# A change to a kernel

A Trainium2 kernel in Tile for eight cores. Each change is traced through the code before it is run; then its result is given, and at the end why.

## The inputs

From the reference program:

~~~python
kernel_name = 'mk_early_fusion_d1_tok_img768_r4_2cabc1'
~~~

The reference program's inputs, by name, type and shape, before any split over the cores:

~~~text
x: bfloat16 [8, 3, 96, 96]
txt: bfloat16 [8, 512, 192]
L0_tok_W: bfloat16 [192, 768]
L0_tok_b: bfloat16 [192]
L0_attn_Wq: bfloat16 [192, 192]
L0_attn_Wk: bfloat16 [192, 192]
L0_attn_Wv: bfloat16 [192, 192]
L0_attn_Wo: bfloat16 [192, 192]
L0_attn_gammas: bfloat16 [3]
L0_attn_gn_weight: bfloat16 [192]
L0_attn_gn_bias: bfloat16 [192]
L0_ffn_router_w: bfloat16 [16, 192]
L0_ffn_w1: bfloat16 [192, 3072]
L0_ffn_w2: bfloat16 [3072, 192]
~~~

## The kernel

This version passes the check below.

~~~python
import numpy as np
import ml_dtypes
from concourse import bass, mybir
from concourse.libnrt import get_dma_mask_from_physical, logical_to_physical_core_id, PhysicalAddress
BF = mybir.dt.bfloat16
F32 = mybir.dt.float32
AF = mybir.ActivationFunctionType
OP = mybir.AluOpType
AX = mybir.AxisListType
L = 548
NB = 5
D = 192
NW = 24
NP = 36
EPS = 1e-5
CA = 384
PS = bass.MemoryType.PSUM
def input_shard_spec():
    ax = ("core_a", "core_b", "hbm")
    return {"x": (ax, None, None, None), "txt": (ax, None, None)}
def _expert(w):
    return w if w < 8 else 8 + (w - 8) // 2
def kernel(tc, ins, outs):
    nc = tc.nc
    V, S, G, T, SP = nc.vector, nc.scalar, nc.gpsimd, nc.tensor, nc.sync
    out = outs[0]
    x = ins["x"]
    with (
        tc.tile_pool(name="const", bufs=1) as cp,
        tc.tile_pool(name="sb", bufs=3) as sb,
        tc.tile_pool(name="sbT", bufs=8) as sbT,
        tc.tile_pool(name="psS", bufs=3, space=PS) as psS,
        tc.tile_pool(name="psT", bufs=2, space=PS) as psT,
        tc.tile_pool(name="psO", bufs=1, space=PS) as psO,
        tc.tile_pool(name="psY", bufs=1, space=PS) as psY,
        tc.tile_pool(name="psX", bufs=1, space=PS) as psX,
    ):
        def bank(pool, dt=F32):
            return pool.tile([128, 512 if dt == F32 else 1024], dt, name="bank")
        ntmp = [0]
        def tmp(dt=F32):
            ntmp[0] += 1
            return bank((psO, psY)[ntmp[0] % 2], dt)
        def order(inst, prev):
            tc.add_manual_dep(inst.ins, prev.ins.name,
                              mybir.DependencyInfo(mybir.DependencyClass.NoSync, mybir.DependencyReason.DATA),
                              reason="order")
        ident = cp.tile([128, 128], BF, name="ident")
        h = cp.tile([128, NB, D], BF, name="h")
        wqk = cp.tile([128, 3, D], BF, name="wqk")
        wst = cp.tile([96, 2, 2, D], BF, name="wst")
        wtok = cp.tile([96, 2, 768], BF, name="wtok")
        patch = cp.tile([128, 768], BF, name="patch")
        patchT = cp.tile([128, 6, 128], BF, name="patchT")
        bb = cp.tile([NP, D], BF, name="bb")
        gam = cp.tile([128, 3], BF, name="gam")
        gnp = cp.tile([96, 2, 2], BF, name="gnp")
        rw = cp.tile([16, D], BF, name="rw")
        w1 = cp.tile([96, 2, 3072], BF, name="w1")
        w2 = cp.tile([128, NW, D], BF, name="w2")
        dist = cp.tile([128, L], F32, name="dist")
        dec = cp.tile([128, 3, L], F32, name="dec")
        sel = cp.tile([96, 2, 2, 96], BF, name="sel")
        vmask = cp.tile([128, 4, 128], BF, name="vmask")
        vone = cp.tile([128, 3 * 65], F32, name="vone")
        hd = lambda t: (96 * t + np.arange(96)) // 64
        sel_np = np.zeros((96, 2, 2, 96), np.float32)
        for t in range(2):
            for u in range(2):
                sel_np[:, t, u, :] = hd(t)[:, None] == hd(u)[None, :]
        vm_np = np.zeros((128, 4, 128), np.float32)
        for b in range(4):
            for i in range(5):
                if b < i:
                    vm_np[:, b, 36 + i] = 1.0
        vo_np = np.zeros((128, 3, 65), np.float32)
        vo_np[0:36, :, 64] = 1.0
        sel_d = nc.inline_tensor(sel_np.reshape(96, -1).astype(ml_dtypes.bfloat16), name="sel_c")
        vm_d = nc.inline_tensor(vm_np.reshape(128, -1).astype(ml_dtypes.bfloat16), name="vm_c")
        vo_d = nc.inline_tensor(vo_np.reshape(128, -1), name="vo_c")
        def wload(eng, k, name):
            eng.dma_start(out=wst[:, k, :, :], in_=ins[name][:, :].rearrange("(z p) d -> p z d", p=96))
        def xload(eng, i, c):
            eng.dma_start(out=patch[6 * i:6 * i + 6, 256 * c:256 * c + 256].rearrange("j (r q) -> j r q", r=16),
                          in_=x[0, c, 16 * i:16 * i + 16, :].rearrange("r (j q) -> j r q", q=16))
        S.preload_act_table_set("natural_log_exp_and_others")
        SP.dma_start(out=h[:, 0:4, :], in_=ins["txt"][0, :, :].rearrange("(p s) d -> p s d", s=4))
        SP.dma_start(out=wqk[:, 0, :], in_=ins["L0_attn_Wq"][0:128, :])
        SP.dma_start(out=wqk[:, 1, :], in_=ins["L0_attn_Wk"][0:128, :])
        SP.dma_start(out=wqk[0:64, 2, :], in_=ins["L0_attn_Wq"][128:192, :])
        SP.dma_start(out=wqk[64:128, 2, :], in_=ins["L0_attn_Wk"][128:192, :])
        wload(SP, 0, "L0_attn_Wv")
        S.dma_start(out=wtok[:], in_=ins["L0_tok_W"][:, :].rearrange("(z p) d -> p z d", p=96))
        G.memset(ident[:], 1.0)
        G.affine_select(out=ident[:], in_=ident[:], pattern=[[-1, 128]], compare_op=OP.is_equal,
                        fill=0.0, base=0, channel_multiplier=1)
        G.dma_start(out=gam[:], in_=ins["L0_attn_gammas"][:].partition_broadcast(128))
        G.iota(dist[:], pattern=[[1, L]], base=0, channel_multiplier=-1, allow_small_or_imprecise_dtypes=True)
        V.memset(patch[:], 0.0)
        V.memset(h[:, 4, :], 0.0)
        for n, (i, c) in enumerate([(i, c) for i in range(6) for c in range(3)]):
            xload(G if n % 5 in (1, 3) else SP, i, c)
        SP.dma_start(out=vmask[:].rearrange("p b c -> p (b c)"), in_=vm_d[:, :])
        SP.dma_start(out=bb[:], in_=ins["L0_tok_b"][:].partition_broadcast(NP))
        SP.dma_start(out=vone[:], in_=vo_d[:, :])
        wload(SP, 1, "L0_attn_Wo")
        SP.dma_start(out=rw[:], in_=ins["L0_ffn_router_w"][:, :])
        SP.dma_start(out=gnp[:, 0, :], in_=ins["L0_attn_gn_weight"][:].rearrange("(t p) -> p t", p=96))
        SP.dma_start(out=gnp[:, 1, :], in_=ins["L0_attn_gn_bias"][:].rearrange("(t p) -> p t", p=96))
        SP.dma_start(out=sel[:].rearrange("p a b c -> p (a b c)"), in_=sel_d[:, :])
        SP.dma_start(out=w1[:], in_=ins["L0_ffn_w1"][:, :].rearrange("(t p) w -> p t w", p=96))
        SP.dma_start(out=w2[:, 0:8, :], in_=ins["L0_ffn_w2"][0:1024, :].rearrange("(b p) d -> p b d", p=128))
        SP.dma_start(out=w2[:, 8:24, :].rearrange("p (b s) d -> p b s d", s=2),
                     in_=ins["L0_ffn_w2"][1024:3072, :].rearrange("(b p s) d -> p b s d", p=128, s=2))
        wT = cp.tile([96, 2, 576], BF, name="wT")
        woT = cp.tile([96, 2, D], BF, name="woT")
        rwT = cp.tile([96, 2, 16], BF, name="rwT")
        wtokT = cp.tile([128, 6, D], BF, name="wtokT")
        xn = cp.tile([128, NB, D], BF, name="xn")
        xnT = cp.tile([96, 2, 640], BF, name="xnT")
        qp = [cp.tile([128, 640], BF, name=f"qp{k}") for k in range(3)]
        kA = cp.tile([128, L], BF, name="kA")
        kB = cp.tile([128, L], BF, name="kB")
        va = cp.tile([128, NB, 3, 65], BF, name="va")
        wvp = cp.tile([96, 2, 3, 65], BF, name="wvp")
        lng = cp.tile([128, 3], F32, name="lng")
        epsb = cp.tile([128, 1], F32, name="epsb")
        onesm = cp.tile([128, 2], BF, name="onesm")
        oT = cp.tile([97, 2, 640], BF, name="oT")
        V.memset(epsb[:], EPS)
        V.memset(qp[0][64:128, :], 0.0)
        V.memset(qp[1][0:64, :], 0.0)
        V.memset(qp[2][0:64, :], 0.0)
        V.memset(qp[0][0:64, L:640], 0.0)
        V.memset(qp[1][64:128, L:640], 0.0)
        V.memset(qp[2][64:128, L:640], 0.0)
        V.memset(xnT[:, :, L:640], 0.0)
        G.memset(va[:, 0:4, :, 64:65], 1.0)
        G.memset(patchT[:], 0.0)
        G.memset(wvp[:, :, :, 64:65], 0.0)
        G.memset(onesm[:], 1.0)
        G.memset(onesm[:, 1:2], 0.0)
        G.memset(onesm[0:NP, 1:2], 1.0)
        wd = [L - 128 * i for i in range(NB)]
        sd = [cp.tile([128, 3, wd[i] + 5], F32, name=f"sd{i}") for i in range(NB)]
        pw = [128 * (4 - i) + 128 for i in range(NB)]
        P = [cp.tile([128, 3, pw[i]], BF, name=f"P{i}") for i in range(NB)]
        for i in (3, 2, 1, 0, 4):
            G.memset(sd[i][:, :, wd[i]:wd[i] + 5], -1e30)
            if i:
                G.memset(sd[i][:, :, wd[i] + i:wd[i] + i + 1], 0.0)
            G.memset(P[i][:, :, wd[i] + 5:pw[i]], 0.0)
        st = cp.tile([128, NB, 6], F32, name="st")
        mv = cp.tile([128, NB, 2], F32, name="mv")
        rs = cp.tile([128, NB], F32, name="rs")
        def ln_stats(src, blocks, st, mv, rs):
            for b in blocks:
                V.bn_stats(out=st[:, b, :], in_=src(b))
                V.bn_aggr(out=mv[:, b, :], in_=st[:, b, :])
            b0, b1 = blocks[0], blocks[-1] + 1
            S.activation(out=rs[:, b0:b1], in_=mv[:, b0:b1, 1], func=AF.Ln, bias=epsb[:, 0:1])
            return S.activation(out=rs[:, b0:b1], in_=rs[:, b0:b1], func=AF.Exp, scale=-0.5)
        def ln_apply(eng, src, dst, b, mv, rs):
            return eng.tensor_scalar(out=dst[:, b, :], in0=src(b), scalar1=mv[:, b, 0:1], scalar2=rs[:, b:b + 1],
                              op0=OP.subtract, op1=OP.mult)
        hb = lambda b: h[:, b, :]
        rexp = ln_stats(hb, [0, 1, 2, 3], st, mv, rs)
        for t in range(2):
            pt = bank(psS, BF)
            for k in range(3):
                T.transpose(out=pt[0:96, 128 * k:128 * k + 128], in_=wqk[:, k, 96 * t:96 * t + 96], identity=ident[:])
            S.copy(out=wT[:, t, 0:384], in_=pt[0:96, 0:384])
        pt = tmp(BF)
        for t in range(2):
            for z in range(2):
                T.transpose(out=pt[0:96, 192 * t + 96 * z:192 * t + 96 * z + 96], in_=wst[:, 0, z, 96 * t:96 * t + 96],
                            identity=ident[0:96, 0:96])
        wvev = S.copy(out=wT[:, :, 384:576], in_=pt[0:96, 0:384].rearrange("d (t c) -> d t c", t=2))
        for b in range(4):
            lapply = ln_apply(V, hb, xn, b, mv, rs)
        for t in range(2):
            pt = bank(psT, BF)
            for b in range(4):
                xtr = T.transpose(out=pt[0:96, 128 * b:128 * b + 128], in_=xn[:, b, 96 * t:96 * t + 96], identity=ident[:])
            last_x = (V.tensor_copy if t else S.copy)(out=xnT[:, t, NP:L].rearrange("d (p s) -> d s p", s=4),
                                                      in_=pt[0:96, 0:512].rearrange("d (s p) -> d s p", s=4))
            if t == 0:
                xev = last_x
        for z in range(2):
            pt = tmp(BF)
            for k in range(3):
                for t in range(2):
                    order(T.transpose(out=pt[:, 192 * k + 96 * t:192 * k + 96 * t + 96],
                                      in_=wtok[:, t, 128 * (3 * z + k):128 * (3 * z + k) + 128],
                                      identity=ident[0:96, 0:96]), xtr)
            order(V.tensor_copy(out=wtokT[:, 3 * z:3 * z + 3, :], in_=pt[:, 0:576].rearrange("p (k d) -> p k d", k=3)), last_x)
        order(V.tensor_scalar(out=lng[:], in0=gam[:], scalar1=1e-18, scalar2=None, op0=OP.max), lapply)
        order(S.activation(out=lng[:], in_=lng[:], func=AF.Ln), wvev)
        for hh in range(3):
            order(S.activation(out=dec[:, hh, :], in_=dist[:], func=AF.Exp, scale=lng[:, hh:hh + 1]), xev)
        G.affine_select(out=dec[:, :, 0:128], in_=dec[:, :, 0:128], pattern=[[0, 3], [1, 128]], compare_op=OP.is_ge,
                        fill=0.0, base=0, channel_multiplier=-1)
        def qk(c0, c1):
            n = c1 - c0
            for g in range(3):
                pq = bank(psS) if n > 64 else tmp()
                for t in range(2):
                    T.matmul(out=pq[:, 0:n], lhsT=wT[:, t, 128 * g:128 * g + 128], rhs=xnT[:, t, c0:c1], start=t == 0, stop=t == 1)
                if g == 0:
                    V.tensor_scalar(out=qp[0][0:64, c0:c1], in0=pq[0:64, 0:n], scalar1=0.125, scalar2=None, op0=OP.mult)
                    V.tensor_scalar(out=qp[1][64:128, c0:c1], in0=pq[64:128, 0:n], scalar1=0.125, scalar2=None, op0=OP.mult)
                elif g == 1:
                    S.copy(out=kA[:, c0:c1], in_=pq[:, 0:n])
                else:
                    S.copy(out=kB[:, c0:c1], in_=pq[:, 0:n])
                    S.mul(out=qp[2][64:128, c0:c1], in_=pq[0:64, 0:n], mul=0.125)
        def vblk(b):
            pv = tmp()
            for t in range(2):
                T.matmul(out=pv[:, 0:D], lhsT=xnT[:, t, 128 * b:128 * b + 128], rhs=wT[:, t, 384:576], start=t == 0, stop=t == 1)
            (V.tensor_copy if b % 2 else S.copy)(out=va[:, b, :, 0:64], in_=pv[:, 0:D].rearrange("p (h e) -> p h e", h=3))
        qk(NP, L)
        for b in (3, 2, 1):
            vblk(b)
        for t in range(2):
            G.tensor_copy(out=wvp[:, t, :, 0:64], in_=wT[:, t, 384:576].rearrange("p (h e) -> p h e", h=3))
        G.memset(oT[96:97, 1, :], 1.0)
        px = bank(psX)
        pt = bank(psT, BF)
        for k in range(6):
            T.transpose(out=pt[:, 128 * k:128 * k + 128], in_=patch[:, 128 * k:128 * k + 128], identity=ident[:])
        V.tensor_copy(out=patchT[:, :, 0:NP], in_=pt[:, 0:768].rearrange("p (k c) -> p k c", k=6)[:, :, 0:NP])
        pe = tmp()
        for k in range(6):
            T.matmul(out=pe[:, 0:D], lhsT=patchT[:, k, :], rhs=wtokT[:, k, :], start=k == 0, stop=k == 5)
        V.tensor_tensor(out=h[0:NP, 4, :], in0=pe[0:NP, 0:D], in1=bb[:], op=OP.add)
        ln_stats(hb, [4], st, mv, rs)
        ln_apply(V, hb, xn, 4, mv, rs)
        pt = tmp(BF)
        for t in range(2):
            T.transpose(out=pt[0:96, 128 * t:128 * t + 128], in_=xn[:, 4, 96 * t:96 * t + 96], identity=ident[:])
        S.copy(out=xnT[:, :, 0:NP], in_=pt[0:96, 0:256].rearrange("d (t c) -> d t c", t=2)[:, :, 0:NP])
        vblk(0)
        pv = tmp()
        for b in range(4):
            T.matmul(out=pv[:, 0:195], lhsT=vmask[:, b, :], rhs=va[:, b, :, :].rearrange("p h e -> p (h e)"),
                     start=b == 0, stop=False)
        for t in range(2):
            T.matmul(out=pv[:, 0:195], lhsT=xnT[:, t, 512:640], rhs=wvp[:, t, :, :].rearrange("p h e -> p (h e)"),
                     start=False, stop=t == 1)
        V.tensor_tensor(out=va[:, 4, :, :].rearrange("p h e -> p (h e)"), in0=pv[:, 0:195], in1=vone[:], op=OP.add)
        qk(0, NP)
        pt = tmp(BF)
        for t in range(2):
            for z in range(2):
                T.transpose(out=pt[0:96, 192 * t + 96 * z:192 * t + 96 * z + 96],
                            in_=wst[:, 1, z, 96 * t:96 * t + 96], identity=ident[0:96, 0:96])
        S.copy(out=woT[:], in_=pt[0:96, 0:384].rearrange("d (t c) -> d t c", t=2))
        pt = tmp(BF)
        for t in range(2):
            T.transpose(out=pt[0:96, 16 * t:16 * t + 16], in_=rw[:, 96 * t:96 * t + 96], identity=ident[0:16, 0:16])
        S.copy(out=rwT[:], in_=pt[0:96, 0:32].rearrange("d (t c) -> d t c", t=2))
        units = [(i, hh) for i in (3, 2, 1, 0, 4) for hh in range(3)]
        nms, pTs, pos = {}, {}, {}
        def stage_a(i, hh):
            w = wd[i]
            c0 = 128 * i
            if hh == 0:
                nms[i] = cp.tile([128, 4], F32, name=f"nm{i}")
            nm = nms[i]
            kk = kB if hh == 2 else kA
            parts = [(0, w)] if w <= 512 else [(0, 274), (274, w)]
            init = 0.0 if i else -3.0e38
            for z, (a0, a1) in enumerate(parts):
                sp_ = bank(psS)
                T.matmul(out=sp_[:, 0:a1 - a0], lhsT=qp[hh][:, c0:c0 + 128], rhs=kk[:, c0 + a0:c0 + a1], start=True, stop=True)
                k = hh if z == len(parts) - 1 else 3
                V.tensor_tensor_reduce(out=sd[i][:, hh, a0:a1], in0=sp_[:, 0:a1 - a0], in1=dec[:, hh, a0:a1], scale=1.0,
                                       scalar=init, op0=OP.mult, op1=OP.max, accum_out=nm[:, k:k + 1])
                init = nm[:, 3:4]
            V.tensor_scalar(out=nm[:, hh:hh + 1], in0=nm[:, hh:hh + 1], scalar1=-1.0, scalar2=None, op0=OP.mult)
            S.activation(out=P[i][:, hh, 0:w + 5], in_=sd[i][:, hh, :], func=AF.Exp, bias=nm[:, hh:hh + 1])
        def stage_b(i, hh):
            nj = NB - i
            pt = bank(psT, BF)
            for j in range(nj):
                T.transpose(out=pt[:, 128 * j:128 * j + 128], in_=P[i][:, hh, 128 * j:128 * j + 128], identity=ident[:])
            pT = sbT.tile([128, 640], BF, name="pT")
            (V.tensor_copy if hh == 1 else S.copy)(out=pT[:, 0:128 * nj], in_=pt[:, 0:128 * nj])
            pTs[i, hh] = pT
        def stage_c(i, hh):
            nj = NB - i
            if hh == 0:
                pos[i] = bank(psO)[:, 0:195].rearrange("p (h e) -> p h e", h=3)
            pov, pT = pos[i], pTs[i, hh]
            for j in range(nj):
                T.matmul(out=pov[:, hh, :], lhsT=pT[:, 128 * j:128 * j + 128], rhs=va[:, i + j, hh, :], start=j == 0, stop=j == nj - 1)
            if hh < 2:
                return
            c0 = 128 * i
            rc = sb.tile([128, 3], F32, name="rc")
            V.reciprocal(out=rc[:], in_=pov[:, :, 64])
            ob = sb.tile([128, D], BF, name="ob")
            V.tensor_tensor(out=ob[:].rearrange("p (h e) -> p h e", h=3), in0=pov[:, :, 0:64],
                            in1=rc[:].unsqueeze(2).broadcast_to([128, 3, 64]), op=OP.mult)
            oq = sb.tile([128, D], BF, name="oq")
            G.tensor_tensor(out=oq[:], in0=ob[:], in1=ob[:], op=OP.mult)
            ot = bank(psY, BF)[0:96, 0:256]
            for t in range(2):
                T.transpose(out=ot[:, 128 * t:128 * t + 128], in_=ob[:, 96 * t:96 * t + 96], identity=ident[:])
            S.copy(out=oT[0:96, :, c0:c0 + 128], in_=ot.rearrange("d (t c) -> d t c", t=2))
            mc = 1 if i == 4 else 0
            for k, src in enumerate((ob, oq)):
                for t in range(2):
                    T.matmul(out=px[0:96, 2 * t + k:2 * t + k + 1], lhsT=src[:, 96 * t:96 * t + 96], rhs=onesm[:, mc:mc + 1],
                             start=(i, k, t) == (units[0][0], 0, 0), stop=i == units[-1][0], skip_group_check=True)
        LOOK = 6
        for u in units[:LOOK]:
            stage_a(*u)
        for n, u in enumerate(units):
            if n + LOOK < len(units):
                stage_a(*units[n + LOOK])
            stage_b(*u)
            if n:
                stage_c(*units[n - 1])
        stage_c(*units[-1])
        xn2 = cp.tile([128, NB, D], BF, name="xn2")
        xn2T = cp.tile([96, 2, 640], BF, name="xn2T")
        gsum = cp.tile([96, 2, 2], BF, name="gsum")
        m2 = cp.tile([96, 2], F32, name="m2")
        ga = cp.tile([96, 2], F32, name="ga")
        gv = cp.tile([96, 2], F32, name="gv")
        gc = cp.tile([96, 2], BF, name="gc")
        woS = cp.tile([97, 2, D], BF, name="woS")
        st2 = cp.tile([128, NB, 6], F32, name="st2")
        mv2 = cp.tile([128, NB, 2], F32, name="mv2")
        rs2 = cp.tile([128, NB], F32, name="rs2")
        nmr = cp.tile([128, NB], F32, name="nmr")
        acb = [bank(psS) for _ in range(3)]
        place = {0: (0, 0), 1: (0, 1), 2: (1, 0), 3: (2, 0), 4: (2, 1)}
        acc = {b: acb[k][:, 256 * u:256 * u + D] for b, (k, u) in place.items()}
        for b in range(NB):
            T.matmul(out=acc[b], lhsT=ident[:], rhs=h[:, b, :], start=place[b][1] == 0, stop=False, skip_group_check=True)
        V.tensor_copy(out=gsum[:].rearrange("p t k -> p (t k)"), in_=px[0:96, 0:4])
        pgv = px[0:96, 32:36].rearrange("p (u k) -> p u k", u=2)
        for u in range(2):
            for t in range(2):
                T.matmul(out=pgv[:, u, :], lhsT=sel[:, t, u, :], rhs=gsum[:, t, :], start=t == 0, stop=t == 1)
        RN = 1.0 / (64.0 * L)
        S.activation(out=m2[:], in_=pgv[:, :, 0], func=AF.Square, scale=RN)
        V.scalar_tensor_tensor(out=gv[:], in0=pgv[:, :, 1], scalar=RN, in1=m2[:], op0=OP.mult, op1=OP.subtract)
        V.tensor_scalar(out=gv[:], in0=gv[:], scalar1=0.0, scalar2=EPS, op0=OP.max, op1=OP.add)
        S.activation(out=gv[:], in_=gv[:], func=AF.Ln)
        S.activation(out=gv[:], in_=gv[:], func=AF.Exp, scale=-0.5)
        V.tensor_tensor(out=ga[:], in0=gv[:], in1=gnp[:, 0, :], op=OP.mult)
        V.scalar_tensor_tensor(out=m2[:], in0=pgv[:, :, 0], scalar=RN, in1=ga[:], op0=OP.mult, op1=OP.mult)
        V.tensor_tensor(out=gc[:], in0=gnp[:, 1, :], in1=m2[:], op=OP.subtract)
        V.tensor_scalar(out=woS[0:96, 0, :], in0=woT[:, 0, :], scalar1=ga[:, 0:1], scalar2=None, op0=OP.mult)
        S.mul(out=woS[0:96, 1, :], in_=woT[:, 1, :], mul=ga[:, 1:2])
        pr = px[:, 320:512]
        for t in range(2):
            T.matmul(out=pr, lhsT=gc[:, t:t + 1].broadcast_to([96, 128]), rhs=woT[:, t, :], start=t == 0, stop=t == 1)
        S.copy(out=woS[96:97, 1, :], in_=pr[96:97, :])
        def ocol(t, b):
            r = oT[0:96 + t, t, :]
            return r[:, 0:128] if b == 4 else r[:, NP:L].rearrange("d (p s) -> d s p", s=4)[:, b, :]
        def wo_ln(blocks, after):
            b0, nb1 = blocks[0], blocks[-1] + 1
            for t in range(2):
                for b in blocks:
                    m = T.matmul(out=acc[b], lhsT=ocol(t, b), rhs=woS[0:96 + t, t, :], start=False, stop=t == 1, skip_group_check=True)
                    if after:
                        order(m, after[0])
            for b in blocks:
                i = V.bn_stats(out=st2[:, b, :], in_=acc[b])
                if after:
                    order(i, after[1])
            for b in blocks:
                agg = V.bn_aggr(out=mv2[:, b, :], in_=st2[:, b, :])
            S.activation(out=rs2[:, b0:nb1], in_=mv2[:, b0:nb1, 1], func=AF.Ln, bias=epsb[:, 0:1])
            e = S.activation(out=rs2[:, b0:nb1], in_=rs2[:, b0:nb1], func=AF.Exp, scale=-0.5)
            return m, agg, e
        def norm_t(blocks, act):
            b0, nb1 = blocks[0], blocks[-1] + 1
            for b in blocks:
                if b in act:
                    V.scalar_tensor_tensor(out=nmr[:, b:b + 1], in0=mv2[:, b, 0:1], scalar=-1.0, in1=rs2[:, b:b + 1], op0=OP.mult, op1=OP.mult)
            for b in blocks:
                if b in act:
                    S.activation(out=xn2[:, b, :], in_=acc[b], func=AF.Identity, bias=nmr[:, b:b + 1], scale=rs2[:, b:b + 1])
                else:
                    ln_apply(V, lambda b: acc[b], xn2, b, mv2, rs2)
                pt = bank(psT, BF)
                for t in range(2):
                    T.transpose(out=pt[0:96, 128 * t:128 * t + 128], in_=xn2[:, b, 96 * t:96 * t + 96], identity=ident[:])
                (V.tensor_copy if b == 1 else S.copy)(out=xn2T[:, :, 128 * b:128 * b + 128],
                                                      in_=pt[0:96, 0:256].rearrange("d (t c) -> d t c", t=2))
        def router(blocks, comb, cscr, ps):
            nb = len(blocks)
            b0 = blocks[0]
            lgb = bank(ps)
            lg = lgb[:, 0:16 * nb].rearrange("p (b e) -> p b e", b=nb)
            for k, b in enumerate(blocks):
                for t in range(2):
                    T.matmul(out=lg[:, k, :], lhsT=xn2T[:, t, 128 * b:128 * b + 128], rhs=rwT[:, t, :], start=t == 0, stop=t == 1)
            m8 = cp.tile([128, nb, 8], F32, name=f"m8{b0}")
            th = cp.tile([128, nb, 16], F32, name=f"th{b0}")
            dn = cp.tile([128, nb, 16], F32, name=f"dn{b0}")
            mr = cp.tile([128, nb, 16], F32, name=f"mr{b0}")
            cb = cp.tile([128, 128], BF, name=f"cb{b0}")
            sm = cp.tile([128, nb], F32, name=f"sm{b0}")
            G.memset(cb[:], 0.0)
            for k in range(nb):
                V.max(out=m8[:, k, :], in_=lg[:, k, :])
            V.tensor_tensor(out=th[:], in0=lg, in1=m8[:, :, 0:1].broadcast_to([128, nb, 16]), op=OP.subtract)
            order(S.activation(out=th[:], in_=th[:], func=AF.Tanh, scale=0.5), gtab)
            for k in range(nb):
                V.match_replace(out=mr[:, k, :], in_to_replace=m8[:, k, :], in_values=lg[:, k, :], imm_value=-3.0e38)
            V.tensor_tensor(out=mr[:], in0=mr[:], in1=lg, op=OP.is_lt)
            V.tensor_scalar(out=dn[:], in0=th[:], scalar1=-1.0, scalar2=1.0, op0=OP.mult, op1=OP.add)
            V.reciprocal(out=dn[:], in_=dn[:])
            V.scalar_tensor_tensor(out=mr[:], in0=th[:], scalar=1.0, in1=mr[:], op0=OP.add, op1=OP.mult)
            V.tensor_tensor(out=mr[:], in0=mr[:], in1=dn[:], op=OP.mult)
            V.reduce_sum(out=sm[:], in_=mr[:], axis=AX.X)
            V.reciprocal(out=sm[:], in_=sm[:])
            V.tensor_tensor(out=cb[:, 0:16 * nb].rearrange("p (b e) -> p b e", b=nb), in0=mr[:],
                            in1=sm[:].unsqueeze(2).broadcast_to([128, nb, 16]), op=OP.mult)
            pc = bank(ps, BF)
            T.transpose(out=pc[:, 0:128], in_=cb[:], identity=ident[:])
            cT = cp.tile([48, 128], BF, name=f"cT{b0}")
            V.tensor_copy(out=cT[0:16 * nb, :], in_=pc[0:16 * nb, 0:128])
            for k in range(nb):
                (SP, S)[k % 2].dma_start(out=cscr[:, 128 * k:128 * k + 128], in_=cT[16 * k:16 * k + 16, :])
            for z in range(2):
                SP.dma_start(out=comb[:, 8 * z:8 * z + 8, :], in_=cscr[8 * z:8 * z + 8, :].partition_broadcast(128))
        combA = cp.tile([128, 16, CA], BF, name="combA")
        combB = cp.tile([128, 16, 256], BF, name="combB")
        A, B = [0, 1, 2], [3, 4]
        ia = wo_ln(A, None)
        ib = wo_ln(B, ia)
        gtab = S.preload_act_table_set("gelu_apprx_tanh_and_others")
        order(gtab, ib[2])
        norm_t(A, (2,))
        norm_t(B, (4,))
        router(A, combA, nc.dram_tensor("cscrA", [16, CA], BF), psO)
        router(B, combB, nc.dram_tensor("cscrB", [16, 256], BF), psY)
        osb = cp.tile([128, NB, D], BF, name="osb")
        hT = [cp.tile([128, 640], BF, name=f"hT{w}") for w in range(NW)]
        for w in range(NW):
            G.memset(hT[w][:, L:640], 0.0)
        phpool = (psT, psX, psT, psO, psY)
        nph = [0]
        def up(w, c0, c1, comb):
            n = c1 - c0
            ph = bank(phpool[nph[0] % 5])
            nph[0] += 1
            if w < 8:
                lt = lambda t: w1[:, t, 128 * w:128 * w + 128]
            else:
                e, s = (w - 8) // 2, (w - 8) % 2
                lt = lambda t: w1[:, t, 1024 + 256 * e:1280 + 256 * e].rearrange("p (q s) -> p q s", s=2)[:, :, s]
            for t in range(2):
                T.matmul(out=ph[:, 0:n], lhsT=lt(t), rhs=xn2T[:, t, c0:c1], start=t == 0, stop=t == 1)
            gi = S.activation(out=hT[w][:, c0:c1], in_=ph[:, 0:n], func=AF.Gelu_apprx_tanh)
            if c0 == 0:
                order(gi, gtab)
            V.tensor_tensor(out=hT[w][:, c0:c1], in0=hT[w][:, c0:c1], in1=comb[:, _expert(w), 0:n], op=OP.mult)
        def down(w, blocks):
            for b in blocks:
                T.matmul(out=acc[b], lhsT=hT[w][:, 128 * b:128 * b + 128], rhs=w2[:, w, :],
                         start=False, stop=w == NW - 1, skip_group_check=True)
        for w in range(NW):
            up(w, 0, CA, combA)
        for w in range(NW):
            up(w, CA, L, combB)
            down(w, (0, 1))
        V.tensor_copy(out=osb[:, 0:2, :], in_=acb[0][:].rearrange("p (u c) -> p u c", u=2)[:, :, 0:D])
        for b in (2, 3, 4):
            for w in range(NW):
                down(w, (b,))
            (S.copy if b == 2 else V.tensor_copy)(out=osb[:, b, :], in_=acc[b])
        pieces = [(0, 2), (2, 3), (3, 4), (4, 5)]
        ev = [cp.tile([128, 8, (b1 - b0) * D], BF, name=f"ev{b0}") for b0, b1 in pieces]
        txto = out[:, NP:L, :].rearrange("r (p s) d -> p r s d", s=4)
        pato = out[:, 0:NP, :].rearrange("r p d -> p r d")
        with tc.collective(replica_groups=[list(range(8))], shared_outs=[e[:] for e in ev], sems=len(pieces)) as cc:
            for arm in tc.SwitchCoreId([mybir.EngineType.Pool, mybir.EngineType.SP], n=128):
                rank = arm.logical % 8
                phys = [logical_to_physical_core_id(arm.logical - rank + r, arm.node_id_4) for r in range(8)]
                if rank:
                    pa = PhysicalAddress.from_phys(phys[0], node_id=arm.node_id_4)
                    mask = get_dma_mask_from_physical(phys[rank], phys[0])
                    for k, (b0, b1) in enumerate(pieces):
                        n = NP if b0 == 4 else 128
                        cc.remote_dma(ev[k][0:n, rank, :], osb[0:n, b0:b1, :].rearrange("p s d -> p (s d)"),
                                      remote_sem=cc.sems[k], pid=pa.pnc, routing_id=pa.rid, dma_engine_mask=mask)
                else:
                    cc.wait_entry_barrier(synchronizes=[e[:] for e in ev])
                    tot = sum(bin(get_dma_mask_from_physical(phys[r], phys[0])).count("1") for r in range(1, 8))
                    for k, (b0, b1) in enumerate(pieces):
                        if b0 < 4:
                            own, dst = txto[:, 0, b0:b1, :], txto[:, 1:8, b0:b1, :]
                            src, osrc = ev[k][:, 1:8, :].rearrange("p r (s d) -> p r s d", d=D), osb[:, b0:b1, :]
                        else:
                            own, dst, src, osrc = pato[:, 0, :], pato[:, 1:8, :], ev[k][0:NP, 1:8, :], osb[0:NP, 4, :]
                        SP.dma_start(out=own, in_=osrc)
                        cc.wait_inc(cc.sems[k], tot, acquire=[ev[k][:]])
                        SP.dma_start(out=dst, in_=src)
~~~

## The check

Each version is built for the chip and then run in the instruction-level simulator with its race detector on. The run must end, and the outputs must be finite and agree with the reference within bounds. A version can fail by a data race, a semaphore race, a deadlock, NaN or inf, wrong values, a read of memory that it has not written, or a refusal by the build. The simulator fills memory that was never written with NaN and refuses most reads of bytes that still belong to an earlier tile. Tile gives a tile its slot at its first write; tiles of one tag take their slots in the order in which the code first writes them, while other ready work may be reordered; a deadlock over slots is found when the kernel is built. The race detector takes semaphore waits and drains, with what follows from them, as order. Queue order serves between TensorE's matmuls and transposes, except in the row-tile case below; on another engine it does not order a compute instruction's write after an earlier compute instruction's read, whatever the distance. It also counts as data races, when nothing orders them, two engines on one PSUM bank and 32-partition quadrant, reads included; two matmuls from different row tiles of one tiling mode into one bank and quadrant; and two Pool instructions in which different Q7 cores both read or both write the same 16 partitions, the cores being counted from each operand's start partition. A wait on an engine's compute instruction covers its earlier compute instructions. Most reads of SBUF or PSUM bytes last written under another tensor's name are refused, padding included.

## Change 1, to the kernel above

~~~diff
--- before.py
+++ after.py
@@ -1,3 +1,4 @@
+import dataclasses
 import numpy as np
 import ml_dtypes
 from concourse import bass, mybir
@@ -56,7 +57,7 @@
         gam = cp.tile([128, 3], BF, name="gam")
         gnp = cp.tile([96, 2, 2], BF, name="gnp")
         rw = cp.tile([16, D], BF, name="rw")
-        w1 = cp.tile([96, 2, 3072], BF, name="w1")
+        w1 = cp.tile([128, 2, 3072], BF, name="w1")
         w2 = cp.tile([128, NW, D], BF, name="w2")
         dist = cp.tile([128, L], F32, name="dist")
         dec = cp.tile([128, 3, L], F32, name="dec")
@@ -108,13 +109,14 @@
         SP.dma_start(out=gnp[:, 0, :], in_=ins["L0_attn_gn_weight"][:].rearrange("(t p) -> p t", p=96))
         SP.dma_start(out=gnp[:, 1, :], in_=ins["L0_attn_gn_bias"][:].rearrange("(t p) -> p t", p=96))
         SP.dma_start(out=sel[:].rearrange("p a b c -> p (a b c)"), in_=sel_d[:, :])
-        SP.dma_start(out=w1[:], in_=ins["L0_ffn_w1"][:, :].rearrange("(t p) w -> p t w", p=96))
+        SP.dma_start(out=w1[:, 0, :], in_=ins["L0_ffn_w1"][0:128, :])
+        SP.dma_start(out=w1[:, 1, :], in_=ins["L0_ffn_w1"][64:192, :])
         SP.dma_start(out=w2[:, 0:8, :], in_=ins["L0_ffn_w2"][0:1024, :].rearrange("(b p) d -> p b d", p=128))
         SP.dma_start(out=w2[:, 8:24, :].rearrange("p (b s) d -> p b s d", s=2),
                      in_=ins["L0_ffn_w2"][1024:3072, :].rearrange("(b p s) d -> p b s d", p=128, s=2))
         wT = cp.tile([96, 2, 576], BF, name="wT")
         woT = cp.tile([96, 2, D], BF, name="woT")
-        rwT = cp.tile([96, 2, 16], BF, name="rwT")
+        rwT = cp.tile([128, 2, 16], BF, name="rwT")
         wtokT = cp.tile([128, 6, D], BF, name="wtokT")
         xn = cp.tile([128, NB, D], BF, name="xn")
         xnT = cp.tile([96, 2, 640], BF, name="xnT")
@@ -138,6 +140,7 @@
         G.memset(va[:, 0:4, :, 64:65], 1.0)
         G.memset(patchT[:], 0.0)
         G.memset(wvp[:, :, :, 64:65], 0.0)
+        G.memset(rwT[0:64, 1, :], 0.0)
         G.memset(onesm[:], 1.0)
         G.memset(onesm[:, 1:2], 0.0)
         G.memset(onesm[0:NP, 1:2], 1.0)
@@ -258,8 +261,9 @@
         S.copy(out=woT[:], in_=pt[0:96, 0:384].rearrange("d (t c) -> d t c", t=2))
         pt = tmp(BF)
         for t in range(2):
-            T.transpose(out=pt[0:96, 16 * t:16 * t + 16], in_=rw[:, 96 * t:96 * t + 96], identity=ident[0:16, 0:16])
-        S.copy(out=rwT[:], in_=pt[0:96, 0:32].rearrange("d (t c) -> d t c", t=2))
+            T.transpose(out=pt[:, 16 * t:16 * t + 16], in_=rw[:, 64 * t:64 * t + 128], identity=ident[0:16, 0:16])
+        S.copy(out=rwT[:, 0, :], in_=pt[:, 0:16])
+        S.copy(out=rwT[64:128, 1, :], in_=pt[64:128, 16:32])
         units = [(i, hh) for i in (3, 2, 1, 0, 4) for hh in range(3)]
         nms, pTs, pos = {}, {}, {}
         def stage_a(i, hh):
@@ -324,8 +328,10 @@
             if n:
                 stage_c(*units[n - 1])
         stage_c(*units[-1])
-        xn2 = cp.tile([128, NB, D], BF, name="xn2")
-        xn2T = cp.tile([96, 2, 640], BF, name="xn2T")
+        xn2 = cp.tile([128, NB, 2, 128], BF, name="xn2")
+        xn2T = cp.tile([128, 2, 512], BF, name="xn2T")
+        xn2P = cp.tile([128, 2, 128], BF, name="xn2P")
+        h2p = cp.tile([NP, D], F32, name="h2p")
         gsum = cp.tile([96, 2, 2], BF, name="gsum")
         m2 = cp.tile([96, 2], F32, name="m2")
         ga = cp.tile([96, 2], F32, name="ga")
@@ -336,11 +342,14 @@
         mv2 = cp.tile([128, NB, 2], F32, name="mv2")
         rs2 = cp.tile([128, NB], F32, name="rs2")
         nmr = cp.tile([128, NB], F32, name="nmr")
-        acb = [bank(psS) for _ in range(3)]
-        place = {0: (0, 0), 1: (0, 1), 2: (1, 0), 3: (2, 0), 4: (2, 1)}
-        acc = {b: acb[k][:, 256 * u:256 * u + D] for b, (k, u) in place.items()}
-        for b in range(NB):
-            T.matmul(out=acc[b], lhsT=ident[:], rhs=h[:, b, :], start=place[b][1] == 0, stop=False, skip_group_check=True)
+        fT = cp.tile([96, 2, 128], BF, name="fT")
+        G.memset(xn2[:, 4, :, :], 0.0)
+        G.memset(fT[:], 0.0)
+        acb = [bank(psT) for _ in range(2)]
+        acc = [acb[b // 2][:, 256 * (b % 2):256 * (b % 2) + D] for b in range(4)]
+        acc4 = px[:, 64:64 + D]
+        for b in range(4):
+            T.matmul(out=acc[b], lhsT=ident[:], rhs=h[:, b, :], start=b % 2 == 0, stop=False, skip_group_check=True)
         V.tensor_copy(out=gsum[:].rearrange("p t k -> p (t k)"), in_=px[0:96, 0:4])
         pgv = px[0:96, 32:36].rearrange("p (u k) -> p u k", u=2)
         for u in range(2):
@@ -354,131 +363,206 @@
         S.activation(out=gv[:], in_=gv[:], func=AF.Exp, scale=-0.5)
         V.tensor_tensor(out=ga[:], in0=gv[:], in1=gnp[:, 0, :], op=OP.mult)
         V.scalar_tensor_tensor(out=m2[:], in0=pgv[:, :, 0], scalar=RN, in1=ga[:], op0=OP.mult, op1=OP.mult)
-        V.tensor_tensor(out=gc[:], in0=gnp[:, 1, :], in1=m2[:], op=OP.subtract)
-        V.tensor_scalar(out=woS[0:96, 0, :], in0=woT[:, 0, :], scalar1=ga[:, 0:1], scalar2=None, op0=OP.mult)
+        igc = V.tensor_tensor(out=gc[:], in0=gnp[:, 1, :], in1=m2[:], op=OP.subtract)
+        order(V.tensor_scalar(out=woS[0:96, 0, :], in0=woT[:, 0, :], scalar1=ga[:, 0:1], scalar2=None, op0=OP.mult), igc)
         S.mul(out=woS[0:96, 1, :], in_=woT[:, 1, :], mul=ga[:, 1:2])
         pr = px[:, 320:512]
         for t in range(2):
-            T.matmul(out=pr, lhsT=gc[:, t:t + 1].broadcast_to([96, 128]), rhs=woT[:, t, :], start=t == 0, stop=t == 1)
+            ipr = T.matmul(out=pr, lhsT=gc[:, t:t + 1].broadcast_to([96, 128]), rhs=woT[:, t, :], start=t == 0, stop=t == 1)
         S.copy(out=woS[96:97, 1, :], in_=pr[96:97, :])
-        def ocol(t, b):
-            r = oT[0:96 + t, t, :]
-            return r[:, 0:128] if b == 4 else r[:, NP:L].rearrange("d (p s) -> d s p", s=4)[:, b, :]
-        def wo_ln(blocks, after):
-            b0, nb1 = blocks[0], blocks[-1] + 1
+        pe_prev = [None]
+        def pch(inst):
+            if pe_prev[0] is not None:
+                order(inst, pe_prev[0])
+            pe_prev[0] = inst
+            return inst
+        pch(ipr)
+        for t in range(2):
+            for b in range(4):
+                pch(T.matmul(out=acc[b], lhsT=oT[0:96 + t, t, NP:L].rearrange("d (p s) -> d s p", s=4)[:, b, :],
+                             rhs=woS[0:96 + t, t, :], start=False, stop=t == 1, skip_group_check=True))
+        for t in range(2):
+            pch(T.matmul(out=acc4, lhsT=oT[0:96 + t, t, 0:128], rhs=woS[0:96 + t, t, :], start=t == 0, stop=t == 1,
+                         skip_group_check=True))
+        def rstd(b0, b1):
+            S.activation(out=rs2[:, b0:b1], in_=mv2[:, b0:b1, 1], func=AF.Ln, bias=epsb[:, 0:1])
+            return S.activation(out=rs2[:, b0:b1], in_=rs2[:, b0:b1], func=AF.Exp, scale=-0.5)
+        for b in range(4):
+            i = V.bn_stats(out=st2[:, b, :], in_=acc[b])
+            order(i, igc)
+        for b in range(4):
+            agg = V.bn_aggr(out=mv2[:, b, :], in_=st2[:, b, :])
+        rstd(0, 4)
+        order(V.tensor_tensor(out=h2p[:], in0=acc4[0:NP, :], in1=h[0:NP, 4, :], op=OP.add), agg)
+        V.bn_stats(out=st2[0:NP, 4, :], in_=h2p[:])
+        agg4 = V.bn_aggr(out=mv2[0:NP, 4, :], in_=st2[0:NP, 4, :])
+        S.activation(out=rs2[0:NP, 4:5], in_=mv2[0:NP, 4:5, 1], func=AF.Ln, bias=epsb[0:NP, 0:1])
+        ex4 = S.activation(out=rs2[0:NP, 4:5], in_=rs2[0:NP, 4:5], func=AF.Exp, scale=-0.5)
+        V.scalar_tensor_tensor(out=nmr[:, 2:4], in0=mv2[:, 2:4, 0], scalar=-1.0, in1=rs2[:, 2:4], op0=OP.mult, op1=OP.mult)
+        def win(ap, n=128):
+            v = ap[:, 0:128].unsqueeze(1).broadcast_to([n, 2, 128])
+            lst = [list(x) for x in v.ap]
+            lst[-2] = [64, 2]
+            return dataclasses.replace(v, ap=lst)
+        for b in range(4):
+            if b < 2:
+                V.tensor_scalar(out=xn2[:, b, :, :], in0=win(acc[b]), scalar1=mv2[:, b, 0:1], scalar2=rs2[:, b:b + 1],
+                                op0=OP.subtract, op1=OP.mult)
+            else:
+                S.activation(out=xn2[:, b, :, :], in_=win(acc[b]), func=AF.Identity, bias=nmr[:, b:b + 1], scale=rs2[:, b:b + 1])
+        for b in range(4):
+            pt = bank(psS, BF)
             for t in range(2):
-                for b in blocks:
-                    m = T.matmul(out=acc[b], lhsT=ocol(t, b), rhs=woS[0:96 + t, t, :], start=False, stop=t == 1, skip_group_check=True)
-                    if after:
-                        order(m, after[0])
-            for b in blocks:
-                i = V.bn_stats(out=st2[:, b, :], in_=acc[b])
-                if after:
-                    order(i, after[1])
-            for b in blocks:
-                agg = V.bn_aggr(out=mv2[:, b, :], in_=st2[:, b, :])
-            S.activation(out=rs2[:, b0:nb1], in_=mv2[:, b0:nb1, 1], func=AF.Ln, bias=epsb[:, 0:1])
-            e = S.activation(out=rs2[:, b0:nb1], in_=rs2[:, b0:nb1], func=AF.Exp, scale=-0.5)
-            return m, agg, e
-        def norm_t(blocks, act):
-            b0, nb1 = blocks[0], blocks[-1] + 1
-            for b in blocks:
-                if b in act:
-                    V.scalar_tensor_tensor(out=nmr[:, b:b + 1], in0=mv2[:, b, 0:1], scalar=-1.0, in1=rs2[:, b:b + 1], op0=OP.mult, op1=OP.mult)
-            for b in blocks:
-                if b in act:
-                    S.activation(out=xn2[:, b, :], in_=acc[b], func=AF.Identity, bias=nmr[:, b:b + 1], scale=rs2[:, b:b + 1])
-                else:
-                    ln_apply(V, lambda b: acc[b], xn2, b, mv2, rs2)
-                pt = bank(psT, BF)
+                pch(T.transpose(out=pt[:, 128 * t:128 * t + 128], in_=xn2[:, b, t, :], identity=ident[:]))
+            xev = (S.copy if b < 2 else V.tensor_copy)(out=xn2T[:, :, 128 * b:128 * b + 128],
+                                                      in_=pt[:, 0:256].rearrange("d (t c) -> d t c", t=2))
+        cscrA = nc.dram_tensor("cscrA", [16 * 4, 128], BF)
+        cscrB = nc.dram_tensor("cscrB", [16, NP], BF)
+        combA = cp.tile([128, 16, 512], BF, name="combA")
+        combB = cp.tile([128, 16, NP], BF, name="combB")
+        def router(lhs, nb, early):
+            lgb = bank(psO)
+            lg = lgb[:, 0:16 * nb].rearrange("p (b e) -> p b e", b=nb)
+            for k in range(nb):
                 for t in range(2):
-                    T.transpose(out=pt[0:96, 128 * t:128 * t + 128], in_=xn2[:, b, 96 * t:96 * t + 96], identity=ident[:])
-                (V.tensor_copy if b == 1 else S.copy)(out=xn2T[:, :, 128 * b:128 * b + 128],
-                                                      in_=pt[0:96, 0:256].rearrange("d (t c) -> d t c", t=2))
-        def router(blocks, comb, cscr, ps):
-            nb = len(blocks)
-            b0 = blocks[0]
-            lgb = bank(ps)
-            lg = lgb[:, 0:16 * nb].rearrange("p (b e) -> p b e", b=nb)
-            for k, b in enumerate(blocks):
-                for t in range(2):
-                    T.matmul(out=lg[:, k, :], lhsT=xn2T[:, t, 128 * b:128 * b + 128], rhs=rwT[:, t, :], start=t == 0, stop=t == 1)
-            m8 = cp.tile([128, nb, 8], F32, name=f"m8{b0}")
-            th = cp.tile([128, nb, 16], F32, name=f"th{b0}")
-            dn = cp.tile([128, nb, 16], F32, name=f"dn{b0}")
-            mr = cp.tile([128, nb, 16], F32, name=f"mr{b0}")
-            cb = cp.tile([128, 128], BF, name=f"cb{b0}")
-            sm = cp.tile([128, nb], F32, name=f"sm{b0}")
+                    pch(T.matmul(out=lg[:, k, :], lhsT=lhs(t, k), rhs=rwT[:, t, :], start=t == 0, stop=t == 1))
+            yield
+            m8 = cp.tile([128, nb, 8], F32, name=f"m8{nb}")
+            th = cp.tile([128, nb, 16], F32, name=f"th{nb}")
+            dn = cp.tile([128, nb, 16], F32, name=f"dn{nb}")
+            mr = cp.tile([128, nb, 16], F32, name=f"mr{nb}")
+            cb = cp.tile([128, 128], BF, name=f"cb{nb}")
+            sm = cp.tile([128, nb], F32, name=f"sm{nb}")
             G.memset(cb[:], 0.0)
             for k in range(nb):
                 V.max(out=m8[:, k, :], in_=lg[:, k, :])
             V.tensor_tensor(out=th[:], in0=lg, in1=m8[:, :, 0:1].broadcast_to([128, nb, 16]), op=OP.subtract)
-            order(S.activation(out=th[:], in_=th[:], func=AF.Tanh, scale=0.5), gtab)
+            if early:
+                ex = S.activation(out=th[:], in_=th[:], func=AF.Exp)
+                order(gtab(), ex)
+            else:
+                order(S.activation(out=th[:], in_=th[:], func=AF.Tanh, scale=0.5), gtab())
             for k in range(nb):
                 V.match_replace(out=mr[:, k, :], in_to_replace=m8[:, k, :], in_values=lg[:, k, :], imm_value=-3.0e38)
             V.tensor_tensor(out=mr[:], in0=mr[:], in1=lg, op=OP.is_lt)
-            V.tensor_scalar(out=dn[:], in0=th[:], scalar1=-1.0, scalar2=1.0, op0=OP.mult, op1=OP.add)
-            V.reciprocal(out=dn[:], in_=dn[:])
-            V.scalar_tensor_tensor(out=mr[:], in0=th[:], scalar=1.0, in1=mr[:], op0=OP.add, op1=OP.mult)
-            V.tensor_tensor(out=mr[:], in0=mr[:], in1=dn[:], op=OP.mult)
-            V.reduce_sum(out=sm[:], in_=mr[:], axis=AX.X)
+            if not early:
+                V.tensor_scalar(out=dn[:], in0=th[:], scalar1=-1.0, scalar2=1.0, op0=OP.mult, op1=OP.add)
+                V.reciprocal(out=dn[:], in_=dn[:])
+                V.scalar_tensor_tensor(out=mr[:], in0=th[:], scalar=1.0, in1=mr[:], op0=OP.add, op1=OP.mult)
+                th = dn
+            for k in range(nb):
+                V.tensor_tensor_reduce(out=mr[:, k, :], in0=mr[:, k, :], in1=th[:, k, :], scale=1.0, scalar=0.0,
+                                       op0=OP.mult, op1=OP.add, accum_out=sm[:, k:k + 1])
             V.reciprocal(out=sm[:], in_=sm[:])
-            V.tensor_tensor(out=cb[:, 0:16 * nb].rearrange("p (b e) -> p b e", b=nb), in0=mr[:],
+            V.tensor_tensor(out=cb[:, 0:16 * nb].rearrange("p (e b) -> p b e", b=nb), in0=mr[:],
                             in1=sm[:].unsqueeze(2).broadcast_to([128, nb, 16]), op=OP.mult)
-            pc = bank(ps, BF)
-            T.transpose(out=pc[:, 0:128], in_=cb[:], identity=ident[:])
-            cT = cp.tile([48, 128], BF, name=f"cT{b0}")
-            V.tensor_copy(out=cT[0:16 * nb, :], in_=pc[0:16 * nb, 0:128])
-            for k in range(nb):
-                (SP, S)[k % 2].dma_start(out=cscr[:, 128 * k:128 * k + 128], in_=cT[16 * k:16 * k + 16, :])
-            for z in range(2):
-                SP.dma_start(out=comb[:, 8 * z:8 * z + 8, :], in_=cscr[8 * z:8 * z + 8, :].partition_broadcast(128))
-        combA = cp.tile([128, 16, CA], BF, name="combA")
-        combB = cp.tile([128, 16, 256], BF, name="combB")
-        A, B = [0, 1, 2], [3, 4]
-        ia = wo_ln(A, None)
-        ib = wo_ln(B, ia)
-        gtab = S.preload_act_table_set("gelu_apprx_tanh_and_others")
-        order(gtab, ib[2])
-        norm_t(A, (2,))
-        norm_t(B, (4,))
-        router(A, combA, nc.dram_tensor("cscrA", [16, CA], BF), psO)
-        router(B, combB, nc.dram_tensor("cscrB", [16, 256], BF), psY)
+            pc = lgb[:, 256:384]
+            pch(T.matmul(out=pc, lhsT=cb[:], rhs=ident[:], start=True, stop=True))
+            cT = cp.tile([64, 128], BF, name=f"cT{nb}")
+            V.tensor_copy(out=cT[0:16 * nb, :], in_=pc[0:16 * nb, :])
+            yield cT
+        gt = []
+        def gtab():
+            if not gt:
+                gt.append(S.preload_act_table_set("gelu_apprx_tanh_and_others"))
+                order(gt[0], ex4)
+            return gt[0]
+        rA = router(lambda t, k: xn2T[:, t, 128 * k:128 * k + 128], 4, True)
+        next(rA)
+        order(V.tensor_scalar(out=xn2[0:NP, 4, :, :], in0=win(h2p[:], NP), scalar1=mv2[0:NP, 4, 0:1], scalar2=rs2[0:NP, 4:5],
+                              op0=OP.subtract, op1=OP.mult), xev)
         osb = cp.tile([128, NB, D], BF, name="osb")
-        hT = [cp.tile([128, 640], BF, name=f"hT{w}") for w in range(NW)]
+        hT = [cp.tile([128, 512], BF, name=f"hT{w}") for w in range(NW)]
+        hP = [cp.tile([128, 12, NP], BF, name=f"hP{k}") for k in range(2)]
+        seq5 = [psS, psS, psS, psY, psX]
+        nph = [0]
+        def w1c(w, t):
+            if w < 8:
+                return lambda r0, r1: w1[r0:r1, t, 128 * w:128 * w + 128]
+            e, s = (w - 8) // 2, (w - 8) % 2
+            return lambda r0, r1: w1[r0:r1, t, 1024 + 256 * e:1280 + 256 * e].rearrange("p (q s) -> p q s", s=2)[:, :, s]
+        def wide(w, out, rhs, start):
+            t = w % 2
+            pch(T.matmul(out=out, lhsT=w1c(w, t)(0, 128), rhs=rhs[:, t, :], start=start, stop=False, skip_group_check=True))
+        def half(w, out, rhs):
+            t = 1 - w % 2
+            r0 = 64 * t
+            pch(T.matmul(out=out, lhsT=w1c(w, t)(r0, r0 + 64), rhs=rhs[r0:r0 + 64, t, :], start=False, stop=True,
+                         skip_group_check=True))
+        def up(g, banks):
+            ws = range(4 * g, 4 * g + 4)
+            ph = {}
+            for w in ws:
+                ph[w] = bank(banks[nph[0] % len(banks)])
+                nph[0] += 1
+                wide(w, ph[w][:], xn2T, True)
+            for w in ws:
+                half(w, ph[w][:], xn2T)
+            for w in ws:
+                order(S.activation(out=hT[w][:], in_=ph[w][:], func=AF.Gelu_apprx_tanh), gtab())
+        def gate(g):
+            for w in range(4 * g, 4 * g + 4):
+                V.tensor_tensor(out=hT[w][:], in0=hT[w][:], in1=combA[:, _expert(w), :], op=OP.mult)
+        def down(ws, blocks):
+            for w in ws:
+                for b in blocks:
+                    pch(T.matmul(out=acc[b], lhsT=hT[w][:, 128 * b:128 * b + 128], rhs=w2[:, w, :],
+                                 start=False, stop=w == NW - 1, skip_group_check=True))
+        up(0, seq5)
+        (cTA,) = rA
+        SP.dma_start(out=cscrA[:, :], in_=cTA[:])
+        for z in range(8):
+            SP.dma_start(out=combA[:, 2 * z:2 * z + 2, :].rearrange("p e c -> p (e c)"),
+                         in_=cscrA[8 * z:8 * z + 8, :].rearrange("r c -> (r c)").partition_broadcast(128))
+        gate(0)
+        up(1, seq5)
+        gate(1)
+        pt = bank(psO, BF)
+        for t in range(2):
+            pch(T.transpose(out=pt[:, 128 * t:128 * t + 128], in_=xn2[:, 4, t, :], identity=ident[:]))
+        V.tensor_copy(out=xn2P[:], in_=pt[:, 0:256].rearrange("d (t c) -> d t c", t=2))
+        up(2, seq5)
+        gate(2)
+        rP = router(lambda t, k: xn2P[:, t, :], 1, False)
+        next(rP)
+        up(3, seq5)
+        gate(3)
+        (cTP,) = rP
+        SP.dma_start(out=cscrB[:, :], in_=cTP[0:16, 0:NP])
+        SP.dma_start(out=combB[:].rearrange("p e c -> p (e c)"), in_=cscrB[:, :].rearrange("e c -> (e c)").partition_broadcast(128))
+        down(range(0, 4), (0, 1))
+        up(4, seq5)
+        gate(4)
+        down(range(4, 10), (0, 1))
+        up(5, seq5)
+        gate(5)
+        down(range(10, 14), (0, 1))
+        php = [bank(psO), bank(psX)]
         for w in range(NW):
-            G.memset(hT[w][:, L:640], 0.0)
-        phpool = (psT, psX, psT, psO, psY)
-        nph = [0]
-        def up(w, c0, c1, comb):
-            n = c1 - c0
-            ph = bank(phpool[nph[0] % 5])
-            nph[0] += 1
-            if w < 8:
-                lt = lambda t: w1[:, t, 128 * w:128 * w + 128]
-            else:
-                e, s = (w - 8) // 2, (w - 8) % 2
-                lt = lambda t: w1[:, t, 1024 + 256 * e:1280 + 256 * e].rearrange("p (q s) -> p q s", s=2)[:, :, s]
-            for t in range(2):
-                T.matmul(out=ph[:, 0:n], lhsT=lt(t), rhs=xn2T[:, t, c0:c1], start=t == 0, stop=t == 1)
-            gi = S.activation(out=hT[w][:, c0:c1], in_=ph[:, 0:n], func=AF.Gelu_apprx_tanh)
-            if c0 == 0:
-                order(gi, gtab)
-            V.tensor_tensor(out=hT[w][:, c0:c1], in0=hT[w][:, c0:c1], in1=comb[:, _expert(w), 0:n], op=OP.mult)
-        def down(w, blocks):
-            for b in blocks:
-                T.matmul(out=acc[b], lhsT=hT[w][:, 128 * b:128 * b + 128], rhs=w2[:, w, :],
-                         start=False, stop=w == NW - 1, skip_group_check=True)
+            wide(w, php[w % 2][:, NP * (w // 2):NP * (w // 2) + NP], xn2P[:, :, 0:NP], w < 2)
         for w in range(NW):
-            up(w, 0, CA, combA)
+            half(w, php[w % 2][:, NP * (w // 2):NP * (w // 2) + NP], xn2P[:, :, 0:NP])
+        for k in range(2):
+            S.activation(out=hP[k][:].rearrange("p w c -> p (w c)"), in_=php[k][:, 0:12 * NP], func=AF.Gelu_apprx_tanh)
+            V.tensor_tensor(out=hP[k][:, 0:4, :], in0=hP[k][:, 0:4, :],
+                            in1=combB[:, 0:8, :].rearrange("p (e k) c -> p e k c", k=2)[:, :, k, :], op=OP.mult)
+            V.tensor_tensor(out=hP[k][:, 4:12, :], in0=hP[k][:, 4:12, :], in1=combB[:, 8:16, :], op=OP.mult)
+        down(range(14, 24), (0, 1))
+        V.tensor_copy(out=osb[:, 0:2, :], in_=acb[0][:].rearrange("p (u c) -> p u c", u=2)[:, :, 0:D])
+        for b in (2, 3):
+            down(range(NW), (b,))
+            (S.copy if b == 2 else V.tensor_copy)(out=osb[:, b, :], in_=acc[b])
+        pf = bank(psY)
         for w in range(NW):
-            up(w, CA, L, combB)
-            down(w, (0, 1))
-        V.tensor_copy(out=osb[:, 0:2, :], in_=acb[0][:].rearrange("p (u c) -> p u c", u=2)[:, :, 0:D])
-        for b in (2, 3, 4):
-            for w in range(NW):
-                down(w, (b,))
-            (S.copy if b == 2 else V.tensor_copy)(out=osb[:, b, :], in_=acc[b])
+            for c in range(2):
+                pch(T.matmul(out=pf[0:96, NP * c:NP * c + NP], lhsT=w2[:, w, 96 * c:96 * c + 96], rhs=hP[w % 2][:, w // 2, :],
+                             start=w == 0 and c == 0, stop=w == NW - 1, skip_group_check=True))
+        S.copy(out=fT[:, :, 0:NP], in_=pf[0:96, 0:2 * NP].rearrange("p (c k) -> p c k", c=2))
+        po = bank(psS)
+        for c in range(2):
+            pch(T.matmul(out=po[:, 96 * c:96 * c + 96], lhsT=fT[:, c, :], rhs=ident[0:96, 0:96], start=c == 0, stop=True,
+                         skip_group_check=True))
+        V.tensor_tensor(out=osb[0:NP, 4, :], in0=po[0:NP, 0:D], in1=h2p[:], op=OP.add)
         pieces = [(0, 2), (2, 3), (3, 4), (4, 5)]
         ev = [cp.tile([128, 8, (b1 - b0) * D], BF, name=f"ev{b0}") for b0, b1 in pieces]
         txto = out[:, NP:L, :].rearrange("r (p s) d -> p r s d", s=4)
~~~

### Trace

**Step 1. Hunks in order.**
- `import dataclasses`.
- `w1` becomes `[128, 2, 3072]`, loaded by two DMAs of rows 0:128 and 64:192.
- `rwT` becomes `[128, 2, 16]`; Pool zeroes `rwT[0:64, 1, :]`; the router transposes take 64-step windows.
- `xn2` becomes `[128, NB, 2, 128]`, `xn2T` `[128, 2, 512]`; `xn2P`, `h2p`, `fT` are new.
- `acb` moves from three psS banks to two psT banks; patch block 4 goes to `acc4 = px[:, 64:256]`.
- `pch` chains TensorE instructions; `win` builds an overlapping read.
- The router is a generator on psO; `cb` is laid out `(e b)`; `gtab` becomes a function.
- `up` splits into `wide` and `half`, in groups of four over psS×3, psY, psX.
- Patch columns get `php`, `hP`, `pf`, `fT`, `po`.

**Step 2. Does the window split cover 192 features once?** For w=0, `t = w % 2` is 0: `wide` uses `w1[0:128, 0]` and `xn2T[:, 0]`, features 0–127. `half` has t=1, r0=64: `w1[64:128, 1]` holds rows 64+64..64+127, that is 128–191, and `xn2T[64:128, 1]` holds the same. For w=1, wide t=1 gives 64–191 and half t=0 gives 0–63. w=23 is like w=1. Column expressions for w=23 end at 1280+256·7 = 3072. Coverage is exact.

**Step 3. Router weights.** `rwT[:, 0, :]` receives features 0–127. `rwT[64:128, 1, :]` receives `pt[64:128, 16:32]`, features 128–191. Rows 0–63 of index 1 are zeroed by Pool, so the overlap 64–127 is not counted twice. All bytes have a writer.

**Step 4. `win`.** The shape is `[n, 2, 128]` with steps 64 and 1, elements 0–127 and 64–191 of 192. It stays inside `acc[b]`, and inside `h2p` with n=36. Partition dim 0 is untouched. Whether `dataclasses.replace` accepts this access-pattern object is not shown by the printed lines.

**Step 5. PSUM bits in px and acb.** `start=b % 2 == 0`: b=0 clears bank 0, b=1 overwrites on clear bits; b=2 and 3 likewise in bank 1. Later matmuls into them use `start=False`. In px, sums sit at columns 0–3, `pgv` at 32–35, `acc4` at 64–255, `pr` at 320–511. Each start clears bits of finished groups only: `pch(ipr)` places `acc4` after `pr`. The `acc4` pair is t=0 start, t=1 add. `pr` is read by ScalarE in the same bank, but the `acc4` matmuls read `woS[96:97]` for t=1, and Tile serialises a bank between engines for t=0.

**Step 6. Row tiles.** `half` has K=64 at row 0 or 64. In `up`, each w has its own bank: w0 psS, w1 psS, w2 psS, w3 psY. In `php[w % 2]`, even w all use row tile 64 in the psO bank, odd w all use row tile 0 in the psX bank. So no bank sees two 64-row tiles without a reader between. A `wide` followed by a `half` in one bank is a full-array matmul and a 64-row one, two tiling modes; the check names row tiles of one mode. The Trainium skill's tensor engine page says matmuls start and end in program order, so the add follows the overwrite. This remains the most delicate order in the change.

**Step 7. Slots.** Sequence: up(0) psS, psS, psS, psY; up(1) psX, psS×3; up(2) psY, psX, psS, psS; up(3) psS, psY, psX, psS; up(4) psS, psS, psY, psX; up(5) psS×3, psY. Then psO and psX for `php`, psY for `pf`, psS for `po`. Could the chained TensorE order wait on something behind it? up(1) needs px free: its last reader is the `h2p` add, whose inputs precede. It needs up(0)'s gelus, which need up(0)'s halves, earlier in the chain. psO: `lgb` of A ends at the `cT` copy before `pt`; `pt` ends at the `xn2P` copy; `lgb` of P ends at `cTP`, before `php`. psT is held by `acb` to the end and nobody else asks for it. No cycle.

**Step 8. `gtab` edge.** up(0) runs before `(cTA,) = rA`, so `gtab()` is first created there, and later `order(gtab(), ex)` makes it follow an Exp written afterwards. Is that circular? `ex` needs `th`, which needs the logit matmuls, issued at `next(rA)` before up(0). `ex` needs nothing from gelu. The edge points forward in the code yet closes no cycle; edges are drawn when scheduling, by name. Unpacking the generator gets exactly one more yield, so the tuple unpack succeeds.

**Step 9. Router arithmetic and layout.** Early: exp(l−max) masked, summed, divided. Late: (1+tanh)/(1−tanh) of half the argument equals the same exponential. `dn` is at least 1. `cb` column is e·nb+b; `pc = cb.T` gives row 4e+b, column p. `cscrA` rows 8z..8z+7 are experts 2z and 2z+1, 1024 values, matching `combA[:, 2z:2z+2, :]` with column 128b+p. For P: 16×36 = 576 values match `combB`. `cb` is zeroed before the transposing matmul, which reads all 128 columns. `pc` lies at columns 256–383 of `lgb`, clear of logits 0–63, and its start touches finished groups.

**Step 10. Unwritten bytes.** `xn2[36:128, 4]` is zeroed by Pool; `xn2P` is written whole. `mv2`, `rs2`, `st2` at block 4 are used at 0:NP only. `hT` is `[128, 512]`, written whole by gelu, so the removed memset is not missed. `fT` is zeroed, then columns 0–35 written. `osb[0:NP, 4]` is written and only n=NP rows are sent.

**Step 11. Patch FFN.** w=0 and w=1 start their `php` bank; w=2 at columns 36–71 finds clear bits and overwrites; w=23 ends at column 432. `hP[k]` slots 0–3 take expert 2e+k = w; slots 4–11 take 8+j. `pf` starts once at w=0, c=0; c=1 overwrites. `po[tok, 96c+j] = fT[j, c, tok]`, then `h2p` adds the residual; text blocks carry theirs in `acc`. Downs cover 0–3, 4–9, 10–13, 14–23 for blocks 0 and 1, each after its gate; blocks 2 and 3 take all 24.

**Step 12. Legality and space.** New Vector operations have at most one PSUM input and start at partition 0; Pool memsets touch SBUF from partition 0. Matmul outputs are at most 512 fp32. SBUF shrinks: `hT` and `combB` fall by more than `combA`, `hP`, `h2p` and `fT` add.

**Step 13. Forecast.** No fault was met. The riskiest new access is the 64-row `half` accumulating on the `wide` output; `t = 1 - w % 2` with `php[w % 2]` keeps one row tile per bank. Lesser doubts are the forward `gtab` edge and `dataclasses.replace`. A pass is expected.

Verdict before the run: it passes the check (chance of passing: 75 in 100).

### Result

The version passed the check.

## Why change 1 passed

A near version read memory that it had not written, or went out of bounds:

~~~text
concourse.bass_interp.WorkerFailure: Worker process crashed during simulation: 1 (exit code 1), 2 (exit code 1), 3 (exit code 1), 4 (exit code 1), 5 (exit code 1), 6 (exit code 1), 7 (exit code 1), 8 (exit code 1)
Worker 1 raised RuntimeError: Attempt to read data for sbuf tensor combA_781 (id: 104) accessed memory that's uninitialized
(The other workers' errors are in this exception's `raised`, and on stderr.)
~~~

From that version to this one:

~~~diff
--- before.py
+++ after.py
@@ -501,4 +501,6 @@
             for w in ws:
                 order(S.activation(out=hT[w][:], in_=ph[w][:], func=AF.Gelu_apprx_tanh), gtab())
+        def gate(g):
+            for w in range(4 * g, 4 * g + 4):
                 V.tensor_tensor(out=hT[w][:], in0=hT[w][:], in1=combA[:, _expert(w), :], op=OP.mult)
         def down(ws, blocks):
@@ -513,5 +515,7 @@
             SP.dma_start(out=combA[:, 2 * z:2 * z + 2, :].rearrange("p e c -> p (e c)"),
                          in_=cscrA[8 * z:8 * z + 8, :].rearrange("r c -> (r c)").partition_broadcast(128))
+        gate(0)
         up(1, seq5)
+        gate(1)
         pt = bank(psO, BF)
         for t in range(2):
@@ -519,7 +523,9 @@
         V.tensor_copy(out=xn2P[:], in_=pt[:, 0:256].rearrange("d (t c) -> d t c", t=2))
         up(2, seq5)
+        gate(2)
         rP = router(lambda t, k: xn2P[:, t, :], 1, False)
         next(rP)
         up(3, seq5)
+        gate(3)
         (cTP,) = rP
         SP.dma_start(out=cscrB[:, :], in_=cTP[0:16, 0:NP])
@@ -527,6 +533,8 @@
         down(range(0, 4), (0, 1))
         up(4, seq5)
+        gate(4)
         down(range(4, 10), (0, 1))
         up(5, seq5)
+        gate(5)
         down(range(10, 14), (0, 1))
         php = [bank(psO), bank(psX)]
~~~

The easiest place to break was the order in which the code writes and reads `combA`. `up(0, seq5)` stands before `(cTA,) = rA` and before the `for z in range(8)` loads that fill `combA`. Tile derives a read-after-write edge from accesses already traced, so a read written above those loads has nothing to wait for.

In the near version the multiply by `combA[:, _expert(w), :]` sat inside `up`, so group 0 (w = 0 to 3) read `combA` ahead of every write to it. Its message names exactly that tensor: "Attempt to read data for sbuf tensor combA_781 ... uninitialized". The message does not name the instruction; by the code, the multiplies in `up(0, seq5)` are the only reads of `combA` above its loads.

Here the multiply lives in `gate`, and `gate(0)` follows the eight loads, which cover experts 0 to 15 and all 512 columns. Group 0's matmuls and gelus still stand above the second half of the router in the code, since they do not need `combA`; the gelus yet run after that half's Exp, by `order(gtab(), ex)`. `gate(1)` follows `up(1, seq5)`, also below the loads. Each `down` over blocks 0 and 1 comes after the gates of its w range: `down(range(0, 4), (0, 1))` after `gate(0)`, and `down(range(4, 10), (0, 1))` after `gate(1)` and `gate(2)`. The deciding rule is Tile's tracking of accesses in code order; the simulator's message shows the result.

The trace in hindsight. What carried the forecast was the breadth of steps 2 to 12, not one deciding step. The real risk was only grazed: step 9 checked the layout of `combA`, and step 11 found the downs "each after its gate", but neither compared `gate(0)` with the loads of `combA` below `up(0, seq5)`. Step 10, on unwritten bytes, left `combA` out. Step 13 ranked the 64-row `half` as riskiest, while the near version broke at `combA`.

The pass settles, for the builder and simulator, the doubts on `dataclasses.replace` with the overlapping `win` read, on the forward `gtab` edge, and on `wide` and `half` sharing a bank. No chip run of these is shown.

To carry over. When work is hoisted above the code that produces a gating tensor in Tile, list every read inside the hoisted function and check that each stands below the writes of the bytes it reads in code order, because a read traced before a write does not wait for it.
